# A change to a kernel

A Trainium2 kernel in raw Bass. Each change is traced through the code before it is run; then its result is given, and at the end why.

## The kernel

This version passes the check below. Parts that the changes do not touch are left out, as marked.

~~~python
from contextlib import ExitStack
import concourse.bass as bass
from concourse import mybir
F32 = mybir.dt.float32
F32R = mybir.dt.float32r
BF16 = mybir.dt.bfloat16
F16 = mybir.dt.float16
I32 = mybir.dt.int32
U16 = mybir.dt.uint16
ALU = mybir.AluOpType
ACT = mybir.ActivationFunctionType
AX = mybir.AxisListType.X
P = 128
BANK = 512
# ... lines 15 to 25 left out
class Queue:
# ... lines 27 to 29 left out
    def after(self, *events):
        for event in events:
            if event is None:
                continue
            counter, value = event
            if self.reached.get(counter, 0) < value:
                self.reached[counter] = value
                self.steps.append(lambda e, c=counter, v=value: e.wait_ge(c.handle, v))
        return self
    def run(self, step, counter=None, by=1):
        if counter is None:
            self.steps.append(step)
            return None
        counter.value += by
        self.steps.append(lambda e: step(e).then_inc(counter.handle, by))
        return counter.now()
    def play(self, engine):
        for step in self.steps:
            step(engine)
def gnn_kernel(nc, x, src, dst, W0, attn_l, attn_r, Wres, W1, a_src1, a_dst1, b1, g1, be1, Wr1, br1,
               W2, a_src2, a_dst2, b2, g2, be2, Wr2, br2, out):
    N, D = x.shape
    E = src.shape[0]
    C0 = W0.shape[0]
    H0 = D // C0
    H1, C1 = a_src1.shape
    HC = H1 * C1
    NT = (N + P - 1) // P
    KT = D // P
    KH = HC // P
# ... lines 60 to 62 left out
    rows = [min(P, N - i * P) for i in range(NT)]
    pieces = [(c, min(BANK, N - c)) for c in range(0, N, BANK)]
    pair_units = [range(i, i + 2) for i in range(0, NT, 2)]
    units = [range(0, 4), range(4, 7), range(7, NT)]
    RING = 8
    GT = 5
    GROUPS = ET // GT
    WIN = 64
    assert GROUPS * GT == ET and GROUPS % 2 == 0 and NT % 2 == 0 and (NT // 2) * WIN <= BANK
    x1_dram = nc.dram_tensor("x1_spill", (N, D), F32, kind="Internal").ap()
    base_dram = nc.dram_tensor("base_spill", (N, D), F32, kind="Internal").ap()
    with ExitStack() as ctx:
        def sbuf(name, free, dt=F32, parts=P):
            return ctx.enter_context(nc.sbuf_tensor(name, [parts] + list(free), dt))
        def counter(name):
# ... lines 78 to 93 stand in the diff
        tiny = sbuf("tiny", [1])
        ones_col = sbuf("ones_col", [1])
# ... lines 96 to 103 stand in the diff
            n = 1
            for s in shape:
                n *= s
            words = n if dt in (F32, F32R, I32) else n // 2
            ap = region[0:parts, start:start + words]
            if dt != F32:
                ap = ap.bitcast(dt)
            if len(shape) == 2:
                ap = ap.rearrange("p (a b) -> p a b", a=shape[0])
            if len(shape) == 3:
                ap = ap.rearrange("p (a b c) -> p a b c", a=shape[0], b=shape[1])
            return ap
        CT = view(R1, 0, [NT, N], U16)
# ... lines 117 to 119 left out
        def edge_view(shape, dt=F32, parts=P):
# ... lines 121 to 147 left out
        acc0 = view(R3, NT * D, [NT, D])
# ... lines 149 to 152 left out
        ring = view(R1, 0, [RING, N])
# ... lines 154 to 167 left out
        def load(name, dst_ap, src_ap, *waits):
            c = counter("dma_" + name)
            sync.after(*waits)
            return sync.run(lambda e: e.dma_start(dst_ap, src_ap), c, 16)
        def rows_in(name, tile_ap, dram, *waits):
            full = (NT - 1) * P
            a = load(name + "_full", tile_ap[:, 0:NT - 1, :],
                     dram[0:full, :].rearrange("(t p) d -> p t d", p=P), *waits)
            b = load(name + "_last", tile_ap[0:rows[-1], NT - 1, :], dram[full:N, :])
            return a, b
        def spread(vec, parts=P):
# ... lines 179 to 193 left out
        ev = pool.run(lambda e: e.memset(zeros, 0.0), c_const)
        pool.after(ev)
        pool.run(lambda e: e.affine_select(out=ident[:, :], in_=ident[:, :], compare_op=ALU.not_equal, fill=1.0,
                                           base=0, pattern=[[-1, P]], channel_multiplier=1), c_const)
# ... lines 198 to 205 left out
        c_dve = counter("dve_done")
        c_act = counter("act_done")
        c_pe = counter("pe_done")
# ... lines 209 to 217 left out
        ev = dve.run(lambda e: e.tensor_reduce(group_ends[:, 1:2], groups_f, AX, ALU.max), c_dve)
        dve.after(ev)
        ev = dve.run(lambda e: e.tensor_scalar(group_ends[:, 0:1], group_ends[:, 0:1], float(N - WIN), None, ALU.min),
                     c_dve)
# ... lines 222 to 232 left out
        ev = pe.run(lambda e: e.matmul(banks[4][0:EP, 0:GROUPS], group_ends[:, 0:1].to_broadcast([GROUPS, EP]),
                                       ident[0:GROUPS, 0:GROUPS], start=True, stop=True), c_pe)
        dve.after(ev)
        dve.run(lambda e: e.tensor_copy(base_i[:, 0:GROUPS], banks[2][0:1, 0:GROUPS]), c_dve)
        ev = dve.run(lambda e: e.tensor_reduce(widest, banks[2][0:1, P:P + GROUPS], AX, ALU.max), c_dve)
# ... lines 238 to 241 left out
        ev = dve.run(lambda e: e.tensor_copy(base_all, banks[4][0:EP, 0:GROUPS]), c_dve)
# ... lines 243 to 257 left out
        def windows_dve(e):
# ... lines 259 to 267 left out
            def add(g, half):
                e.wait_ge(c_win_sum.handle, g + 1)
                base = e.value_load(base_i[0:1, bass.ds(g, 1)], min_val=0, max_val=N - WIN)
                window = CT[:, :, bass.ds(base, WIN)].rearrange("p (b i) w -> p b i w", b=2)
                e.wait_ge(c_win_added.handle, g)
                e.tensor_tensor(window, window, psum_window(half), ALU.add).then_inc(c_win_added.handle, 1)
# ... lines 274 to 289 left out
        def all_dve(e):
            for g in range(NT // 2):
# ... lines 292 to 305 left out
                e.tensor_scalar(src_f, src_f, float(-2 * P), None, ALU.add).then_inc(c_all_kept.handle, 1)
# ... lines 307 to 315 left out
        dve.steps.append(lambda e: e.drain().then_inc(c_counted.handle, 1))
        c_counted.value = 1
        ev_counted = c_counted.now()
        def windows_pe(e, g):
# ... lines 320 to 326 left out
            for j in range(GT):
                t = g * GT + j
                e.wait_ge(c_win_hot.handle, t + 1)
                for i in range(NT):
                    at = (i % (NT // 2)) * WIN
# ... lines 332 to 378 left out
        for _ in range(3):
# ... lines 380 to 391 left out
        ev = pe.run(lambda e: e.transpose(banks[b_w][:, 2 * P:2 * P + C0], Wres_twice.rearrange("p a b -> p (a b)"),
                                          ident[0:C0, 0:C0]), c_pe)
# ... lines 394 to 406 left out
        ev = pe.run(lambda e: e.matmul(banks[b2_][:, 0:2 * H0], W0_twice.rearrange("p a b -> p (a b)"), attnT,
                                       start=True, stop=True), c_pe)
        act.after(ev)
        for half in range(2):
# ... lines 411 to 454 left out
        def mask_tile(k, ev_ln):
            m = rows[k]
            dve.after(ev_ln)
            dve.run(lambda e: e.scalar_tensor_tensor(
                out=LC[0:m, k, :], in0=LC[0:m, k, :], scalar=NO_EDGE_FACTOR, in1=LC[0:m, k, :], op0=ALU.mult,
# ... lines 460 to 466 stand in the diff
            b = k % 2
            dve.after(turned_free[b])
            act.after(ev_counted, turned_free[b])
            ev_d = dve.run(lambda e: e.tensor_copy(
                turned[b][:, 0:half_tiles, 0:m], CT[:, 0:half_tiles, k * P:k * P + m]), c_turn_dve)
            for lo, hi, n in ((half_tiles, NT - 1, P), (NT - 1, NT, rows[-1])):
                ev_a = act.run(lambda e, lo=lo, hi=hi, n=n: e.copy(
# ... lines 474 to 496 left out
        ring_free = [None] * RING
        ring_at = [0]
        turn_at = [0]
        turn_free = [count_free[0]] * 2
        col_at = [0]
        acc_free = [count_free[1]] * 4
# ... lines 503 to 547 left out
        def columns(s, unit_rows, slots, col_ap, free_evs, bias_of):
            m = rows[s]
            b = turn_at[0] % 2
            turn_at[0] += 1
            pe.after(turn_free[b])
            w = 0
            stretch = {}
            for (slot, ev_s), (h, i) in zip(slots, unit_rows):
                pe.after(ev_s)
                n = rows[i]
                ev = pe.run(lambda e, slot=slot, n=n, w=w: e.transpose(
                    turn_banks[b][0:m, w:w + n], ring[0:n, slot, s * P:s * P + m], ident[0:n, 0:n]), c_pe)
                stretch[h] = stretch.get(h, (w, w))[0], w + n
                w += n
            if s == NT - 1:
                for slot, _ in slots:
                    ring_free[slot] = ev
            act.after(ev, *free_evs)
            for h, (lo, hi) in stretch.items():
                turn_free[b] = act.run(lambda e, h=h, lo=lo, hi=hi: e.activation(
                    col_ap[0:m, lo:hi], turn_banks[b][0:m, lo:hi], ACT.Exp, bias=bias_of(h)), c_act)
# ... lines 569 to 579 stand in the diff
                n = self.att_slope.shape[2]
                dve.run(lambda e: e.tensor_scalar(self.att_slope, att[:, :, 0:n], SLOPE, None, ALU.mult), c_dve)
                return dve.run(lambda e: e.tensor_scalar(self.att_rest, att[:, :, 0:n], 1.0 - SLOPE, None,
                                                         ALU.mult), c_dve)
        junk_written = [None]
        row_ready = []
        max_free = [None, None]
        def attention(net, n_heads, begin_head, column, use, finish):
            G, U = net.together, len(net.units)
            todo = [(g, u) for g in range(n_heads // G) for u in range(U)]
            made = {}
# ... lines 591 to 606 left out
            def rows_of(unit):
                g, u = unit
                return [(h, i) for h in range(g * G, (g + 1) * G) for i in net.units[u]]
            for n in range(len(todo) + 1):
                new = todo[n] if n < len(todo) else None
                old = todo[n - 1] if n else None
                plan = {}
                if new:
# ... lines 615 to 624 left out
                    def maximum(j, h, i, half=half):
                        if j == 0:
                            dve.after(max_free[half // 4])
                        edge_maximum(i, row_buf(h), row_evs[h], half + j, net.junk)
                        row_readers[h].append(junk_written[0])
# ... lines 630 to 636 stand in the diff
                    def score(j, i, half=half, state=state, new=new):
                        slot, relu_ev = state[j]
                        made[new].append((slot, score_row(i, slot, relu_ev, half + j, state["ev"])))
                        max_free[half // 4] = made[new][-1][1]
                    new_rows = list(enumerate(rows_of(new)))
                    R = len(new_rows)
                    plan = {}
                    for j, (h, i) in new_rows:
                        plan.setdefault(j, []).append(lambda j=j, h=h, i=i: maximum(j, h, i))
                    plan[R - 1].append(all_maxima)
                    for j, (h, i) in new_rows:
                        plan.setdefault(2 * j - 0.5, []).append(lambda j=j, h=h, i=i: relu(j, h, i))
                        plan.setdefault(R + j, []).append(lambda j=j, i=i: score(j, i))
                if not old:
                    for n_at, at in enumerate(sorted(plan)):
                        for step in plan[at]:
# ... lines 653 to 669 stand in the diff
        col_slot = {}
        agg_free = [None] * 2
        sum_free = [None] * 2
        sum_done = {}
        recip_read = [None]
        c_sum = counter("col_sums")
        for slot in range(RING):
# ... lines 677 to 684 left out
        def use0(unit, s, tiles):
# ... lines 686 to 690 left out
            ev, stretch = col_slot[unit, s]
# ... lines 692 to 705 left out
            before = (c - 1) % COLS0
# ... lines 707 to 727 left out
        def normalise0(unit, b, tiles, ev):
# ... lines 729 to 732 left out
            at = 0
# ... lines 734 to 754 left out
            for j, i in enumerate(tiles):
                for k in range(2):
                    n = rows[i]
                    dst_ap = acc0[0:n, i, (2 * g + k) * C0:(2 * g + k + 1) * C0]
                    ev = dve.run(lambda e, j=j, k=k, n=n, dst_ap=dst_ap: e.scalar_tensor_tensor(
                        out=dst_ap, in0=ob[0:n, j * P + k * C0:j * P + (k + 1) * C0],
                        scalar=recip[0:n, 2 * j + k:2 * j + k + 1], in1=dst_ap, op0=ALU.mult, op1=ALU.add), c_dve)
            acc_free[2 + b] = recip_read[0] = ev
            acc0_done[0] = ev
# ... lines 764 to 778 stand in the diff
            pool.after(ev)
            return pool.run(lambda e: e.tensor_tensor(rstd[0:m, i:i + 1], rstd[0:m, i:i + 1], minus_half[0:m, :],
                                                      ALU.pow), c_pool_rstd)
        norm_ready = {}
        acc0_done = [None]
        def load_x0(i):
            if i < NT:
                ev_x0[i] = load(f"x0_{i}", x0[0:rows[i], i % X0, :], x[i * P:i * P + rows[i], :], x0_read.get(i - X0),
                                ev_rhs)
        def first_sum(i):
            m = rows[i]
            tile = acc0[0:m, i, :]
            dve.after(acc0_done[0], ev_x0[i])
# ... lines 792 to 798 stand in the diff
            dve.after(norm_ready[i])
            ev_x1.append(dve.run(lambda e: e.tensor_scalar(
                tile, tile, moments[0:m, i, 0:1], rstd[0:m, i:i + 1], ALU.subtract, ALU.mult), c_dve))
            ev_spill.append(load(f"x1_out_{i}", x1_dram[i * P:i * P + m, :], tile, ev_x1[-1]))
        W1_first = view(R1, 0, [KT, C1])
        a1_first = [view(R1, KT * C1 + s * C1, [C1]) for s in range(2)]
        w1_ev = {}
        def load_first_weights():
            free = [ring_free[s] for s in range(2)]
# ... lines 808 to 818 left out
        attention(net0, H0, begin0, column0, use0, finish0)
        for step in late0.pop(3):
            step()
        ev_attn0_dve = c_dve.now()
        for s in sorted(late0):
            for step in late0[s]:
# ... lines 825 to 831 stand in the diff
                    turn_at[0] += 1
                    pe.after(turn_free[b])
                    for i in range(c // P, (c + w + P - 1) // P):
# ... lines 835 to 841 stand in the diff
                            dst_ap[:, k, c:c + w], turn_banks[b][:, 0:w]), c_dve)
                    else:
                        act.after(ev, *free_evs)
# ... lines 845 to 851 stand in the diff
        dve.after(ev)
        for i in range(NT):
            m = rows[i]
            block = LC[0:m, i, i * P:i * P + m]
            ev = dve.run(lambda e, m=m, b=block: e.tensor_tensor(b, b, off_diag[0:m, 0:m], ALU.mult), c_dve)
            dve.after(ev)
# ... lines 858 to 879 stand in the diff
        def begin1(h, i):
            if i == 0 and h:
                w1_ev[h] = [
                    load(f"w1_{h}", W1h, W1[:, h * C1:(h + 1) * C1].rearrange("(k p) c -> p k c", p=P),
                         *ev_spill, *ev_x1T, w1_free[0]),
                    load(f"a1s_{h}", a1_b[0], spread(a_src1[h]), vec_free[0]),
                    load(f"a1d_{h}", a1_b[1], spread(a_dst1[h]))]
            weights = W1h if h else W1_first
            a1 = a1_b if h else a1_first
            k = h % 2
            m = rows[i]
            b = misc_at[0] % 2
            misc_at[0] += 1
            pe.after(*ev_x1T, *w1_ev[h], misc_free[b])
            for kk in range(KT):
# ... lines 895 to 907 stand in the diff
                return
            if h:
                w1_free[0] = c_pe.now()
                vec_free[0] = ev
            dve.after(ev)
            for part, factor in ((net1.att_slope, SLOPE), (net1.att_rest, 1.0 - SLOPE)):
                ev = dve.run(lambda e, p=part, f=factor: e.tensor_scalar(
# ... lines 915 to 939 stand in the diff
        def finish1(unit, tiles):
            h, u = unit
            if u == 0:
                ev_b1[h] = load(f"b1_{h}", b1_b, spread(b1[h * C1:(h + 1) * C1]), b1_free[0])
# ... lines 944 to 950 stand in the diff
                n = rows[i]
                ev = dve.run(lambda e, j=j, n=n: e.reciprocal(recip[0:n, j:j + 1], recip[0:n, j:j + 1]), c_dve)
# ... lines 953 to 999 stand in the diff
            m = rows[i]
            pair = (i % 2) * 2
            pe.after(*ev_wr1, ev_v[0], *ev_or, acc_free[pair], acc_free[pair + 1])
            for half in range(2):
                cols = slice(half * BANK, (half + 1) * BANK)
                for k in range(KT):
                    pe.run(lambda e, k=k, m=m, i=i, cols=cols, b=pair + half: e.matmul(
                        acc_banks[b][0:m, :], x1T[:, k, i * P:i * P + m], Wr1_k[k][:, cols],
# ... lines 1008 to 1027 stand in the diff
        h1T = view(R3, 0, [KH, N])
        tail = KH * N
        a2_b = [view(R3, tail + s * D, [D]) for s in range(2)]
        x1_back = [view(R3, tail + (2 + s) * D, [D]) for s in range(2)]
        junk2_at = 2 * NT * D - (N // 2 + 1 + 2 * NT)
        junk2 = view(R3, junk2_at, [N], BF16)
        att_slope2 = view(R3, junk2_at + N // 2 + 1, [NT, 2])
        assert tail + 5 * D <= junk2_at
        br2_row = rowbuf[:, 0, 0:D]
        ones2 = rowbuf[:, 0, D:D + P]
        XL2 = D + 2
        xl2 = view(R2, 0, [NT, XL2])
# ... lines 1040 to 1050 stand in the diff
        ev_wr2 = [load(f"wr2_{k}", Wr2_k[k], Wr2[k * P:(k + 1) * P, :], ev_wr1_done, ev_h1[-1])
# ... lines 1052 to 1058 stand in the diff
        ev_att2 = None
        for i in range(NT):
            m = rows[i]
            pair = (i % 2) * 2
            pe.after(*ev_w2, *ev_h1T, acc_free[pair], acc_free[pair + 1])
            for half, (c, w) in enumerate(halves):
                for k in range(KH):
# ... lines 1066 to 1086 left out
        def base_stage():
            for i in range(NT):
                m = rows[i]
                pair = (i % 2) * 2
# ... lines 1091 to 1102 left out
                for half, (c, w) in enumerate(halves):
                    ev = dve.run(lambda e, m=m, s=s, c=c, w=w, b=pair + half: e.tensor_tensor(
                        x1_back[s][0:m, c:c + w], acc_banks[b][0:m, 0:w], x1_back[s][0:m, c:c + w], ALU.add), c_dve)
                acc_free[pair] = acc_free[pair + 1] = ev
                x1_back_free[s] = load(f"base_{i}", base_dram[i * P:i * P + m, :], x1_back[s][0:m, :], ev)
                ev_base.append(x1_back_free[s])
            ev_wr2_done = c_pe.now()
            act.after(ev_wr2_done)
            for b in range(RING - RING2, first_slot):
# ... lines 1112 to 1126 stand in the diff
        BASE_TILES = (RING - RING2) * N // D - 2
        base_sb = view(R1, 0, [BASE_TILES, D])
        ev_bl, base_read = {}, {}
        def load_base(i, *waits):
            if i < NT:
                ev_bl[i] = load(f"base_in_{i}", base_sb[0:rows[i], i % BASE_TILES, :],
                                base_dram[i * P:i * P + rows[i], :], ev_base[i], base_read.get(i - BASE_TILES), *waits)
        vecs2 = view(R2, vec2_at, [2, D])
        assert vec2_at + 3 * D <= NT * HC
        ev_v2 = [load(f"vec2_{n}", vecs2[:, n, :], spread(v), *ev_h1T) for n, v in enumerate((b2, g2))]
# ... lines 1137 to 1143 stand in the diff
        y_free = [col_free[2]] * 4
        c_out = []
        def split_features(i):
            m = rows[i]
            ev = act.run(lambda e: e.copy(xl2_hi[0:m, i, :], xl2[0:m, i, :]), c_act)
# ... lines 1149 to 1151 left out
        def rows2(u):
            tiles = pair_units[u]
# ... lines 1154 to 1160 left out
            for j, i in enumerate(tiles):
                slot = RING - RING2 + ring_at[0] % RING2
# ... lines 1163 to 1167 left out
        def column2(u, s):
            unit_rows, slots = [(0, i) for i in pair_units[u]], made2[u]
# ... lines 1170 to 1173 left out
            free = [cols2_free[c]] if c in cols2_free else ev_base
            ev, stretch = columns(s, unit_rows, slots, exp2[:, b, :], [exp2_free[b], *free],
                                  lambda h: att_slope2[0:m, s, 0:1])
            w = stretch[0][1]
            act.after(ev)
# ... lines 1179 to 1187 stand in the diff
            n, m = rows[pair_units[u][j]], rows[s]
            pair = 2 * j
            place, *evs = col_ready[u, s]
            pe.after(*evs, xl2_split[s])
            if s == 0:
                pe.after(acc_free[pair], acc_free[pair + 1])
# ... lines 1194 to 1200 left out
        def divide2(u, j, ev):
            i = pair_units[u][j]
            n = rows[i]
            pair = 2 * j
# ... lines 1205 to 1208 left out
            ev = dve.run(lambda e: e.tensor_scalar(
                r, acc_banks[pair + 1][0:n, D - BANK:D - BANK + 1], 1e-16, None, ALU.add), c_dve)
            dve.after(ev)
            ev = dve.run(lambda e: e.reciprocal(r, r), c_dve)
            dve.after(ev)
            for half, (c, w) in enumerate(halves):
                ev = dve.run(lambda e, c=c, w=w, b=pair + half: e.scalar_tensor_tensor(
# ... lines 1216 to 1222 stand in the diff
                dve.after(ev)
                evs.append(dve.run(lambda e, n=n, i=i, y=y: e.scalar_tensor_tensor(
                    out=y, in0=y, scalar=moments[0:n, i, 0:1], in1=vecs2[0:n, 1, :], op0=ALU.subtract,
                    op1=ALU.mult), c_dve))
            for k, (i, n, y, _, place) in enumerate(ready):
                dve.after(evs[k], ev_bl[i])
                evs[k] = base_read[i] = dve.run(lambda e, n=n, i=i, y=y: e.scalar_tensor_tensor(
                    out=y, in0=y, scalar=rstd[0:n, i:i + 1], in1=base_sb[0:n, i % BASE_TILES, :], op0=ALU.mult,
# ... lines 1231 to 1237 stand in the diff
                    y, y, moments[0:n, i, 0:1], rstd[0:n, i:i + 1], ALU.subtract, ALU.mult), c_dve)
                y_free[place] = load(f"out_{i}", out[i * P:i * P + n, :], y, ev)
                c_out.append(y_free[place])
        net2 = Net(1, pair_units, att_slope2, view(R1, RING * N, [NT, 2]), None, None, None, junk2, RING2)
        act.after(net2.scale_terms(ev_att2))
# ... lines 1243 to 1266 left out
        def _(e):
            sync.play(e)
        @block.tensor
        def _(e):
            pe.play(e)
        @block.scalar
        def _(e):
            act.play(e)
        @block.vector
        def _(e):
            dve.play(e)
        @block.gpsimd
        def _(e):
# ... lines 1280 to 1284 left out
def kernel(**inputs):
# ... lines 1286 to 1291 left out
    for name in _INS:
        a = _np.ascontiguousarray(inputs[name])
        arrays[f"in_{name}_dram"] = a
        args.append(nc.dram_tensor(f"in_{name}_dram", a.shape, _mybir.dt.from_np(a.dtype), kind="ExternalInput").ap())
# ... lines 1296 to 1299 left out
~~~

## The check

Each version is built for the chip and then run in the instruction-level simulator with its race detector on. The run must end, and the outputs must be finite and agree with the reference within bounds. A version can fail by a data race, a semaphore race, a deadlock, NaN or inf, wrong values, a read of memory that it has not written, or a refusal by the build. The simulator fills memory that was never written with NaN and refuses most reads of bytes that still belong to an earlier tile.

## Change 1, to the kernel above

~~~diff
--- before.py
+++ after.py
@@ -78,16 +78,14 @@
             return Counter(ctx.enter_context(nc.semaphore(name)))
         LC = sbuf("LC", [NT, N])
         LC2 = LC[:, :, :].rearrange("p a b -> p (a b)")
-        R1 = sbuf("R1", [RING * N + NT * 2 * H0])
         rowbuf = sbuf("rowbuf", [2, N])
-        colbuf = sbuf("colbuf", [3, BANK])
         ident = sbuf("ident", [P])
         off_diag = sbuf("off_diag", [P])
         att = sbuf("att", [NT, 2 * H0])
         diag_count = sbuf("diag_count", [NT])
         diag_ln = sbuf("diag_ln", [NT])
         row_max = sbuf("row_max", [RING])
-        stats = sbuf("stats", [2, 12])
+        stats = sbuf("stats", [2, 6 * H1])
         moments = sbuf("moments", [NT, 2])
         rstd = sbuf("rstd", [NT])
         minus_half = sbuf("minus_half", [1])
@@ -96,8 +94,29 @@
         recip = sbuf("recip", [8])
         psum = ctx.enter_context(nc.psum_tensor("psum", [P, 8, BANK], F32))
         regions = ctx.enter_context(ExitStack())
-        R2 = regions.enter_context(nc.sbuf_tensor("R2", [P, NT * HC], F32))
-        R3 = regions.enter_context(nc.sbuf_tensor("R3", [P, 2 * NT * D], F32))
+        region_at = {}
+        def region(name, words):
+            words = (words + 7) // 8 * 8
+            region_at[name] = sum(region_words)
+            region_words.append(words)
+            return regions.enter_context(nc.sbuf_tensor(name, [P, words], F32))
+        region_words = []
+        colbuf = region("colbuf", 3 * BANK)
+        R1 = region("R1", RING * N + NT * 2 * H0)
+        R2 = region("R2", NT * HC + 2 * NT)
+        R3 = region("R3", 2 * NT * D)
+        def overlay(stack, *places):
+            made, at = [], 0
+            for n, (name, reg, start, shape) in enumerate(places):
+                start += region_at[reg]
+                assert start % 8 == 0 and start >= at
+                if start > at:
+                    stack.enter_context(nc.sbuf_tensor(f"{name}_before", [P, start - at], F32))
+                words = (shape[0] * shape[1] + 7) // 8 * 8
+                t = stack.enter_context(nc.sbuf_tensor(name, [P, words], F32R))
+                made.append(t[:, 0:shape[0] * shape[1]].rearrange("p (a b) -> p a b", a=shape[0]))
+                at = start + words
+            return made
         banks = [psum[:, b, :] for b in range(8)]
         turn_banks, misc_banks, acc_banks = banks[0:2], banks[2:4], banks[4:8]
         def view(region, start, shape, dt=F32, parts=P):
@@ -460,7 +479,7 @@
                 op1=ALU.min), c_dve)
             dve.after(ev_diag)
             return dve.run(lambda e: e.tensor_tensor_reduce(
-                colbuf[0:m, 0, 0:m], CT[0:m, k, k * P:k * P + m], ident[0:m, 0:m], 1.0, 0.0, ALU.mult, ALU.add,
+                colbuf[0:m, 0:m], CT[0:m, k, k * P:k * P + m], ident[0:m, 0:m], 1.0, 0.0, ALU.mult, ALU.add,
                 diag_count[0:m, k:k + 1]), c_dve)
         def widen(k):
             m = rows[k]
@@ -569,11 +588,12 @@
             return turn_free[b], stretch
         class Net:
             def __init__(self, together, units, att_slope, att_rest, src_col, dst_col, row_bufs, junk, ring_slots,
-                         two_first=False, first_slot=0):
+                         two_first=False, ahead=1):
                 self.together, self.units = together, units
                 self.att_slope, self.att_rest, self.src_col, self.dst_col = att_slope, att_rest, src_col, dst_col
                 self.row_bufs, self.junk = row_bufs, junk
-                self.ring_slots, self.first_slot = ring_slots, first_slot
+                self.ring_slots = ring_slots
+                self.ahead = ahead
                 self.two_first = two_first
             def scale_terms(self, *evs):
                 dve.after(*evs)
@@ -630,7 +650,7 @@
                     def all_maxima(g=g, u=u, half=half, state=state):
                         state["ev"] = unit_maxima(net.units[u], half, net.dst_col(g * G), net)
                     def relu(j, h, i, state=state):
-                        slot = net.first_slot + ring_at[0] % net.ring_slots
+                        slot = ring_at[0] % net.ring_slots
                         ring_at[0] += 1
                         state[j] = slot, relu_row(i, row_buf(h), row_evs[h], net.dst_col(h), slot, net)
                         row_readers[h].append(state[j][1])
@@ -653,17 +673,19 @@
                             step()
                         if net.two_first and n_at < NT:
                             begin_head(1, n_at)
-                    column(new, 0, rows_of(new), made[new])
+                    for t in range(net.ahead):
+                        column(new, t, rows_of(new), made[new])
                     continue
                 for s in range(NT):
                     for at in (s - 0.5, s):
                         for step in plan.get(at, []):
                             step()
                     beside(old, s)
-                    if s + 1 < NT:
-                        column(old, s + 1, rows_of(old), made[old])
+                    t = s + net.ahead
+                    if t < NT:
+                        column(old, t, rows_of(old), made[old])
                     elif new:
-                        column(new, 0, rows_of(new), made[new])
+                        column(new, t - NT, rows_of(new), made[new])
                     use(old, s, net.units[old[1]])
                 finish(old, net.units[old[1]])
         col_free0 = [()] * COLS0
@@ -764,15 +786,16 @@
         c_pool_rstd = counter("rstd")
         ev_x0, x0_read, ev_x1, ev_spill = {}, {}, [], []
         stats_read = [None, None]
-        def norm_stats(i, ap, width, waits=()):
+        def halves_of(ap):
+            return [ap[:, 0:D // 2], ap[:, D // 2:D]]
+        def norm_stats(i, parts, waits=()):
             m = rows[i]
-            half = width // 2
             b = i % 2
             dve.after(*waits, stats_read[b])
-            dve.run(lambda e: e.bn_stats(stats[0:m, b, 0:6], ap[:, 0:half]))
-            ev = dve.run(lambda e: e.bn_stats(stats[0:m, b, 6:12], ap[:, half:width]), c_dve)
+            for n, part in enumerate(parts):
+                ev = dve.run(lambda e, n=n, part=part: e.bn_stats(stats[0:m, b, 6 * n:6 * n + 6], part), c_dve)
             dve.after(ev)
-            ev = stats_read[b] = dve.run(lambda e: e.bn_aggr(moments[0:m, i, :], stats[0:m, b, :]), c_dve)
+            ev = stats_read[b] = dve.run(lambda e: e.bn_aggr(moments[0:m, i, :], stats[0:m, b, 0:6 * len(parts)]), c_dve)
             dve.after(ev)
             ev = dve.run(lambda e: e.tensor_scalar(rstd[0:m, i:i + 1], moments[0:m, i, 1:2], LN_EPS, None, ALU.add),
                          c_dve)
@@ -792,7 +815,7 @@
             ev = x0_read[i] = dve.run(lambda e: e.scalar_tensor_tensor(
                 out=tile, in0=tile, scalar=0.0, in1=x0[0:m, i % X0, :], op0=ALU.max, op1=ALU.add), c_dve)
             load_x0(i + X0)
-            norm_ready[i] = norm_stats(i, tile, D, [ev])
+            norm_ready[i] = norm_stats(i, halves_of(tile), [ev])
         def first_norm(i):
             m = rows[i]
             tile = acc0[0:m, i, :]
@@ -825,7 +848,7 @@
                 step()
         ev_attn0_pe = c_pe.now()
         x1T = view(R3, 0, [KT, N])
-        def transpose_rows(src_ap, dst_ap, n_k, tile_evs, free_evs, shared):
+        def transpose_rows(src_of, dst_ap, n_k, tile_evs, free_evs, shared):
             for c, w in pieces:
                 for k in range(n_k):
                     b = turn_at[0] % 2
@@ -835,7 +858,7 @@
                         pe.after(tile_evs[i])
                         ev = pe.run(lambda e, b=b, c=c, i=i, k=k: e.transpose(
                             turn_banks[b][:, i * P - c:i * P - c + rows[i]],
-                            src_ap[0:rows[i], i, k * P:(k + 1) * P], ident[0:rows[i], 0:rows[i]]), c_pe)
+                            src_of(i, k), ident[0:rows[i], 0:rows[i]]), c_pe)
                     if b and shared:
                         dve.after(ev, *free_evs)
                         turn_free[b] = dve.run(lambda e, b=b, c=c, w=w, k=k: e.tensor_copy(
@@ -845,7 +868,7 @@
                         turn_free[b] = act.run(lambda e, b=b, c=c, w=w, k=k: e.copy(
                             dst_ap[:, k, c:c + w], turn_banks[b][:, 0:w]), c_act)
             return list(turn_free)
-        ev_x1T = transpose_rows(acc0, x1T, KT, ev_x1, [ev_attn0_pe, ev_attn0_dve], shared=False)
+        ev_x1T = transpose_rows(lambda i, k: acc0[0:rows[i], i, k * P:(k + 1) * P], x1T, KT, ev_x1, [ev_attn0_pe, ev_attn0_dve], shared=False)
         act.run(lambda e: e.activation(diag_ln[:, 0:NT - 1], diag_count[:, 0:NT - 1], ACT.Ln, bias=2.0, scale=2.0))
         ev = act.run(lambda e: e.activation(diag_ln[0:rows[-1], NT - 1:NT], diag_count[0:rows[-1], NT - 1:NT],
                                             ACT.Ln, bias=2.0, scale=2.0), c_act)
@@ -858,22 +881,39 @@
             ev_LC1 = dve.run(lambda e, m=m, i=i, b=block: e.scalar_tensor_tensor(
                 out=b, in0=ident[0:m, 0:m], scalar=diag_ln[0:m, i:i + 1], in1=b, op0=ALU.mult, op1=ALU.add), c_dve)
         col_free = [None] * 3
-        XL = NT * (C1 + 1)
+        XL1 = C1 + 2
+        XLW = NT * XL1 + 4
         base = NT * D
-        xl = [view(R3, base + b * XL, [NT, C1 + 1]) for b in range(2)]
-        W1h = view(R3, base + 2 * XL, [KT, C1])
-        h_buf = view(R2, 0, [NT, HC])
-        vec_at = base + 2 * XL + KT * C1
+        W1h = view(R3, base + 2 * XLW, [KT, C1])
+        h_buf = view(R2, 0, [H1, NT, C1])
+        vec_at = base + 2 * XLW + KT * C1
         a1_b = [view(R3, vec_at + s * C1, [C1]) for s in range(2)]
         b1_b = view(R3, vec_at + 2 * C1, [C1])
-        assert vec_at + 3 * C1 + NT * 2 * H1 <= 2 * NT * D
-        ring_junk = view(R1, (RING - 1) * N, [N])
-        pool.after(*ev_spill, *ev_x1T)
-        c_ones1 = counter("xl_ones")
+        assert vec_at + 3 * C1 + NT * 2 * H1 <= 2 * NT * D and (H1 - 1) * NT * C1 + XLW <= R2.shape[1]
+        assert XLW % 8 == 0 and H1 % 2 == 0
+        RING1, W2N, COLS1 = 4, len(pair_units[0]) * P, 3
+        junk1 = view(R1, RING1 * N, [N], BF16)
+        exp1_at = RING1 * N + N // 2 + 7
+        exp1 = view(R1, exp1_at, [2, W2N])
+        lo_at = exp1_at + 2 * W2N
+        assert lo_at % 8 == 0 and lo_at + XLW + HC <= RING * N
+        regions.close()
+        with ExitStack() as layer1:
+            cols1_hi, cols1_lo, xl_lo_odd, xl_lo_even, xl_hi_even, xl_hi_odd = overlay(
+                layer1, ("cols1_hi", "colbuf", 0, [COLS1, W2N]), ("cols1_lo", "colbuf", COLS1 * W2N, [COLS1, W2N]),
+                ("xl_lo_odd", "R1", lo_at, [NT, XL1]), ("xl_lo_even", "R2", (H1 - 1) * NT * C1, [NT, XL1]),
+                ("xl_hi_even", "R3", base, [NT, XL1]), ("xl_hi_odd", "R3", base + XLW, [NT, XL1]))
+        xl_hi, xl_lo = [xl_hi_even, xl_hi_odd], [xl_lo_even, xl_lo_odd]
+        ones_pairs = ones_col[:, :].unsqueeze(2).to_broadcast([P, NT, 2])
+        act.after(*ev_spill, *ev_x1T)
+        dve.after(*ev_spill, *ev_x1T)
         for b in range(2):
-            ev_ones1 = pool.run(lambda e, b=b: e.memset(xl[b][:, :, C1:C1 + 1], 1.0), c_ones1)
+            ev_ones_hi = act.run(lambda e, b=b: e.copy(xl_hi[b][:, :, C1:XL1], ones_pairs), c_act)
+            ev_ones_lo = dve.run(lambda e, b=b: e.tensor_tensor(xl_lo[b][:, :, C1:XL1], ones_pairs, ones_pairs,
+                                                                ALU.subtract), c_dve)
         w1_free = [None]
-        xl_free = [None] * 4
+        xl_free = [None] * H1
+        xl_ready = {}
         vec_free = [None]
         b1_free = [None]
         ev_b1 = {}
@@ -895,13 +935,17 @@
                 ev = pe.run(lambda e, kk=kk: e.matmul(
                     misc_banks[b][0:m, 0:C1], x1T[:, kk, i * P:i * P + m], weights[:, kk, :],
                     start=(kk == 0), stop=(kk == KT - 1)), c_pe)
-            dve.after(ev, xl_free[h - 2] if h >= 2 else None, ev_ones1)
-            ev = dve.run(lambda e: e.tensor_copy(xl[k][0:m, i, 0:C1], misc_banks[b][0:m, 0:C1]), c_dve)
-            dve.after(ev, *w1_ev[h])
+            before = xl_free[h - 2] if h >= 2 else None
+            act.after(ev, before)
+            ev_hi = act.run(lambda e: e.copy(xl_hi[k][0:m, i, 0:C1], misc_banks[b][0:m, 0:C1]), c_act)
+            dve.after(ev_hi, before, *w1_ev[h])
+            ev = dve.run(lambda e: e.tensor_tensor(xl_lo[k][0:m, i, 0:C1], misc_banks[b][0:m, 0:C1],
+                                                   xl_hi[k][0:m, i, 0:C1].bitcast(F32), ALU.subtract), c_dve)
+            xl_ready[h] = ev
             for s in range(2):
                 dve.after(ev)
                 ev = dve.run(lambda e, s=s: e.tensor_tensor_reduce(
-                    misc_banks[b][0:m, C1:2 * C1], xl[k][0:m, i, 0:C1], a1[s][0:m, :], 1.0, 0.0, ALU.mult,
+                    misc_banks[b][0:m, C1:2 * C1], misc_banks[b][0:m, 0:C1], a1[s][0:m, :], 1.0, 0.0, ALU.mult,
                     ALU.add, att[0:m, i, 2 * h + s:2 * h + s + 1]), c_dve)
             misc_free[b] = ev
             if i < NT - 1:
@@ -915,25 +959,39 @@
                     p[:, :, 2 * h:2 * h + 2], att[:, :, 2 * h:2 * h + 2], f, None, ALU.mult), c_dve)
             act.after(ev)
             row_ready[:] = [ev]
+        exp1_free = [None, None]
+        c_rest = counter("exp_rest")
         def column1(unit, s, unit_rows, slots):
-            c = col_at[0] % 3
+            c = col_at[0] % COLS1
+            b = col_at[0] % 2
             col_at[0] += 1
-            ev, _ = columns(s, unit_rows, slots, colbuf[:, c, :], [col_free[c]],
-                            lambda h: net1.att_slope[0:rows[s], s, 2 * h:2 * h + 1])
-            col_slot[unit, s] = c, ev
+            m = rows[s]
+            ev, stretch = columns(s, unit_rows, slots, exp1[:, b, :], [exp1_free[b]],
+                                  lambda h: net1.att_slope[0:m, s, 2 * h:2 * h + 1])
+            w = max(hi for _, hi in stretch.values())
+            act.after(ev, col_free[c])
+            ev_hi = act.run(lambda e: e.copy(cols1_hi[0:m, c, 0:w], exp1[0:m, b, 0:w]), c_act)
+            pool.after(ev_hi, col_free[c])
+            ev_lo = exp1_free[b] = pool.run(lambda e: e.tensor_tensor(
+                cols1_lo[0:m, c, 0:w], exp1[0:m, b, 0:w], cols1_hi[0:m, c, 0:w].bitcast(F32), ALU.subtract), c_rest)
+            col_slot[unit, s] = c, ev_hi, ev_lo
+        def acc1(unit, j):
+            return 2 * ((unit[0] * len(pair_units) + unit[1]) % 2) + j
         def use1(unit, s, tiles):
             h, u = unit
-            c, ev = col_slot[unit, s]
+            c, *evs = col_slot[unit, s]
             m = rows[s]
             at = 0
+            pe.after(*evs, xl_ready[h])
             for j, i in enumerate(tiles):
+                a = acc1(unit, j)
                 if s == 0:
-                    pe.after(acc_free[j])
-                pe.after(ev)
+                    pe.after(acc_free[a])
                 n = rows[i]
-                col_free[c] = pe.run(lambda e, j=j, n=n, at=at: e.matmul(
-                    acc_banks[j][0:n, 0:C1 + 1], colbuf[0:m, c, at:at + n], xl[h % 2][0:m, s, :],
-                    start=(s == 0), stop=(s == NT - 1)), c_pe)
+                for step, (col, xs) in enumerate(((cols1_hi, xl_hi), (cols1_hi, xl_lo), (cols1_lo, xl_hi))):
+                    col_free[c] = pe.run(lambda e, a=a, n=n, at=at, step=step, col=col, xs=xs: e.matmul(
+                        acc_banks[a][0:n, 0:XL1], col[0:m, c, at:at + n], xs[h % 2][0:m, s, :],
+                        start=(s == 0 and step == 0), stop=(s == NT - 1 and step == 2)), c_pe)
                 at += n
             if s == NT - 1:
                 xl_free[h] = col_free[c]
@@ -944,7 +1002,7 @@
             dve.after(c_pe.now(), ev_b1[h], recip_read[0])
             for j, i in enumerate(tiles):
                 n = rows[i]
-                ev = dve.run(lambda e, j=j, n=n: e.tensor_scalar(recip[0:n, j:j + 1], acc_banks[j][0:n, C1:C1 + 1],
+                ev = dve.run(lambda e, j=j, n=n: e.tensor_scalar(recip[0:n, j:j + 1], acc_banks[acc1(unit, j)][0:n, C1:C1 + 1],
                                                                  1e-16, None, ALU.add), c_dve)
             dve.after(ev)
             for j, i in enumerate(tiles):
@@ -953,47 +1011,50 @@
             dve.after(ev)
             for j, i in enumerate(tiles):
                 n = rows[i]
-                acc_free[j] = dve.run(lambda e, j=j, n=n, i=i: e.scalar_tensor_tensor(
-                    out=h_buf[0:n, i, h * C1:(h + 1) * C1], in0=acc_banks[j][0:n, 0:C1], scalar=recip[0:n, j:j + 1],
+                acc_free[acc1(unit, j)] = dve.run(lambda e, j=j, n=n, i=i: e.scalar_tensor_tensor(
+                    out=h_buf[0:n, h, i, :], in0=acc_banks[acc1(unit, j)][0:n, 0:C1], scalar=recip[0:n, j:j + 1],
                     in1=b1_b[0:n, :], op0=ALU.mult, op1=ALU.add), c_dve)
-            b1_free[0] = recip_read[0] = acc_free[len(tiles) - 1]
+            b1_free[0] = recip_read[0] = acc_free[acc1(unit, len(tiles) - 1)]
             if h == H1 - 1:
                 for i in tiles:
-                    h_norm[i] = norm_stats(i, h_buf[0:rows[i], i, :], HC, [recip_read[0]])
-            if unit == (H1 - 1, len(units) - 2):
+                    h_norm[i] = norm_stats(i, [h_buf[0:rows[i], k, i, :] for k in range(H1)], [recip_read[0]])
+            if unit == (H1 - 1, len(pair_units) - 2):
                 load_residual_weights()
-        last_slots = len(units[-1])
-        ring_at[0] = (RING - 1 - last_slots - (H1 * NT - last_slots)) % (RING - 1)
-        Wr1_k = [view(R1, k * HC, [HC]) for k in range(KT - 2)] + [view(R1, (RING - 1) * N, [HC]),
-                                                                    view(R3, base + 2 * XL, [HC])]
-        br1_row = view(R3, base + 2 * XL + HC, [HC])
+        ring_at[0] = 0
+        slots_free = 2
+        wr1_at = [0, HC, RING * N - HC]
+        wr1_late_at = [slots_free * N + 4, slots_free * N + 4 + HC]
+        WR1_EARLY = len(wr1_at) + 1
+        Wr1_k = [view(R1, at, [HC]) for at in wr1_at] + [view(R3, base + 2 * XLW, [HC])]
+        Wr1_k += [view(R1, at, [HC]) for at in wr1_late_at]
+        br1_row = view(R3, base + 2 * XLW + HC, [HC])
         vecs1 = view(R3, base, [2, HC])
         ones_row = view(R3, base + 2 * HC, [P])
-        assert (KT - 2) * HC <= (RING - 1 - last_slots) * N and HC <= N and 2 * HC + P <= XL and H1 % 2 == 0
-        assert 2 * HC <= KT * C1 + 2 * C1
+        assert len(Wr1_k) == KT and 2 * HC <= slots_free * N and wr1_late_at[-1] + HC <= RING1 * N
+        assert 2 * HC + P <= XLW and 2 * HC <= KT * C1 + 2 * C1 and H1 * NT % RING1 == 0
         h_norm, ev_wr1, ev_v, ev_or = {}, [], [], []
         def load_residual_weights():
-            free = [ring_free[s] for s in range(RING - 1 - last_slots)] + [junk_written[0]]
-            for k in range(KT - 1):
+            free = [ring_free[s] for s in range(slots_free)] + [w1_free[0], vec_free[0]]
+            for k in range(WR1_EARLY):
                 ev_wr1.append(load(f"wr1_{k}", Wr1_k[k], Wr1[k * P:(k + 1) * P, :], *free))
-            ev_wr1.append(load(f"wr1_{KT - 1}", Wr1_k[KT - 1], Wr1[(KT - 1) * P:KT * P, :], w1_free[0], vec_free[0]))
             ev_v.extend([load("br1", br1_row, spread(br1)),
                          load("g1", vecs1[:, 0, :], spread(g1), xl_free[H1 - 2]),
                          load("be1", vecs1[:, 1, :], spread(be1))])
             pool.after(xl_free[H1 - 2])
             ev_or.append(pool.run(lambda e: e.memset(ones_row, 1.0), counter("ones_row")))
         dve.after(ev_LC1)
-        net1 = Net(1, units, view(R3, vec_at + 3 * C1, [NT, 2 * H1]), view(R1, RING * N, [NT, 2 * H1]),
-                   lambda h: 2 * h, lambda h: 2 * h + 1, [rowbuf[:, 0, :], rowbuf[:, 1, :]], ring_junk, RING - 1,
-                   two_first=True)
+        net1 = Net(1, pair_units, view(R3, vec_at + 3 * C1, [NT, 2 * H1]), view(R1, RING * N, [NT, 2 * H1]),
+                   lambda h: 2 * h, lambda h: 2 * h + 1, [rowbuf[:, 0, :], rowbuf[:, 1, :]], junk1, RING1,
+                   two_first=True, ahead=2)
         attention(net1, H1, begin1, column1, use1, finish1)
         ev_attn1 = c_dve.now()
         ev_attn1_pe = c_pe.now()
+        ev_wr1 += [load(f"wr1_{k}", Wr1_k[k], Wr1[k * P:(k + 1) * P, :], ev_attn1, ev_attn1_pe)
+                   for k in range(WR1_EARLY, KT)]
         W2_EARLY = 5
-        w2_at = [(KT - 2) * HC] + [(RING - 1 - last_slots) * N + k * D for k in range(W2_EARLY - 1)]
-        w2_at += [k * D for k in range(KH - W2_EARLY)]
+        w2_at = [RING1 * N + k * D for k in range(W2_EARLY)] + [k * D for k in range(KH - W2_EARLY)]
         W2_k = [view(R1, at, [D]) for at in w2_at]
-        assert w2_at[0] + D <= w2_at[1] and w2_at[W2_EARLY - 1] + D <= (RING - 1) * N
+        assert w2_at[W2_EARLY - 1] + D <= wr1_at[2]
         ev_w2 = [load(f"w2_{k}", W2_k[k], W2[k * P:(k + 1) * P, :], ev_attn1, ev_attn1_pe) for k in range(W2_EARLY)]
         ev_h1 = []
         for i in range(NT):
@@ -1008,20 +1069,21 @@
                         start=(k == 0), stop=False))
                 ev = pe.run(lambda e, m=m, cols=cols, b=pair + half: e.matmul(
                     acc_banks[b][0:m, :], ones_row[0:1, 0:m], br1_row[0:1, cols], start=False, stop=True), c_pe)
-            hi = h_buf[0:m, i, :]
+            hi = h_buf[0:m, :, i, :]
+            by_head = [vecs1[0:m, n, :].rearrange("p (h c) -> p h c", h=H1) for n in range(2)]
             dve.after(h_norm[i], *ev_v)
-            e1 = dve.run(lambda e, m=m, i=i, hi=hi: e.scalar_tensor_tensor(
-                out=hi, in0=hi, scalar=moments[0:m, i, 0:1], in1=vecs1[0:m, 0, :], op0=ALU.subtract, op1=ALU.mult),
+            e1 = dve.run(lambda e, m=m, i=i, hi=hi, by_head=by_head: e.scalar_tensor_tensor(
+                out=hi, in0=hi, scalar=moments[0:m, i, 0:1], in1=by_head[0], op0=ALU.subtract, op1=ALU.mult),
                 c_dve)
             dve.after(e1)
-            e1 = dve.run(lambda e, m=m, i=i, hi=hi: e.scalar_tensor_tensor(
-                out=hi, in0=hi, scalar=rstd[0:m, i:i + 1], in1=vecs1[0:m, 1, :], op0=ALU.mult, op1=ALU.add), c_dve)
+            e1 = dve.run(lambda e, m=m, i=i, hi=hi, by_head=by_head: e.scalar_tensor_tensor(
+                out=hi, in0=hi, scalar=rstd[0:m, i:i + 1], in1=by_head[1], op0=ALU.mult, op1=ALU.add), c_dve)
             dve.after(e1, ev)
             for half in range(2):
-                cols = slice(half * BANK, (half + 1) * BANK)
-                e1 = dve.run(lambda e, m=m, hi=hi, cols=cols, b=pair + half: e.scalar_tensor_tensor(
-                    out=hi[:, cols], in0=hi[:, cols], scalar=0.0, in1=acc_banks[b][0:m, :], op0=ALU.max,
-                    op1=ALU.add), c_dve)
+                heads = slice(half * H1 // 2, (half + 1) * H1 // 2)
+                e1 = dve.run(lambda e, m=m, hi=hi, heads=heads, b=pair + half: e.scalar_tensor_tensor(
+                    out=hi[:, heads, :], in0=hi[:, heads, :], scalar=0.0,
+                    in1=acc_banks[b][0:m, :].rearrange("p (h c) -> p h c", h=H1 // 2), op0=ALU.max, op1=ALU.add), c_dve)
             acc_free[pair] = acc_free[pair + 1] = e1
             ev_h1.append(e1)
         ev_wr1_done = c_pe.now()
@@ -1040,11 +1102,10 @@
         vec2_at = NT * XL2
         RING2 = 4
         first_slot = RING - 2
-        wr2_at = [(KH - W2_EARLY) * D + k * D for k in range(2)] + [k * D for k in range(KH - W2_EARLY)]
-        wr2_at += [w2_at[0] + k * D for k in range(2)]
+        wr2_at = [(KH - W2_EARLY + k) * D for k in range(3)] + [k * D for k in range(KH - W2_EARLY)] + [w2_at[0]]
         Wr2_k = [view(R3, tail + 4 * D, [D])] + [view(R1, at, [D]) for at in wr2_at]
-        WR2_EARLY = 3
-        assert wr2_at[1] + D <= w2_at[0] and wr2_at[-1] + D <= first_slot * N and len(Wr2_k) == KH
+        WR2_EARLY = 4
+        assert wr2_at[2] + D <= w2_at[0] and wr2_at[-1] + D <= first_slot * N and len(Wr2_k) == KH
         ev_w2 += [load(f"w2_{k}", W2_k[k], W2[k * P:(k + 1) * P, :], ev_wr1_done) for k in range(W2_EARLY, KH)]
         ev_a2 = [load("a2s", a2_b[0], spread(a_src2[0]), ev_h1[-1], ev_wr1_done),
                  load("a2d", a2_b[1], spread(a_dst2[0])), load("br2", br2_row, spread(br2))]
@@ -1052,7 +1113,7 @@
                   for k in range(WR2_EARLY)]
         pool.after(ev_h1[-1], ev_wr1_done)
         ev_or2 = pool.run(lambda e: e.memset(ones2, 1.0), counter("ones_row2"))
-        ev_h1T = transpose_rows(h_buf, h1T, KH, ev_h1, [ev_h1[-1]], shared=True)
+        ev_h1T = transpose_rows(lambda i, k: h_buf[0:rows[i], k * P // C1, i, k * P % C1:k * P % C1 + P], h1T, KH, ev_h1, [ev_h1[-1]], shared=True)
         pool.after(*ev_h1T)
         ev_ones2 = pool.run(lambda e: e.memset(xl2[:, :, D:XL2], 1.0), counter("xl2_ones"))
         halves = [(0, BANK), (BANK, D - BANK)]
@@ -1112,15 +1173,11 @@
                 ring_free[b] = ev_wr2_done
             for i in range(BASE_TILES):
                 load_base(i, ev_wr2_done)
-        W2N = len(pair_units[0]) * P
-        regions.close()
-        xl2_lo = sbuf("xl2_lo", [NT, XL2], F32R)
-        sbuf("r2_rest", [NT * HC - NT * XL2])
-        xl2_hi = sbuf("xl2_hi", [NT, XL2], F32R)
+        cols_at = (NT * XL2 + 7) // 8 * 8
+        xl2_lo, xl2_hi, cols_hi, cols_lo = overlay(
+            ctx, ("xl2_lo", "R2", 0, [NT, XL2]), ("xl2_hi", "R3", 0, [NT, XL2]),
+            ("cols_hi", "R3", cols_at, [NT + 1, W2N]), ("cols_lo", "R3", cols_at + (NT + 1) * W2N, [NT + 1, W2N]))
         xl2_split = []
-        cols_at = NT * XL2
-        cols_hi = sbuf("cols_hi", [NT + 1, W2N], F32R)
-        cols_lo = sbuf("cols_lo", [NT + 1, W2N], F32R)
         assert cols_at + 2 * (NT + 1) * W2N <= junk2_at
         exp2 = rowbuf[:, 0, 0:2 * W2N].rearrange("p (a b) -> p a b", a=2)
         exp2_free = [None, None]
@@ -1137,7 +1194,7 @@
         for b in range(first_slot, RING):
             ring_free[b] = ev_w2_done
         ring_at[0] = RING2 - 2
-        y_bufs = [colbuf[:, :, :].rearrange("p a b -> p (a b)")[:, j * D:(j + 1) * D] for j in range(2)]
+        y_bufs = [view(colbuf, j * D, [D]) for j in range(2)]
         y_bufs += [view(R1, (BASE_TILES + j) * D, [D]) for j in range(2)]
         cols2_free = {}
         col2_at = [0]
@@ -1179,9 +1236,8 @@
             ev_hi = act.run(lambda e: e.copy(cols_hi[0:m, c, 0:w], exp2[0:m, b, 0:w]), c_act)
             pool.after(ev_hi, *free)
             ev_lo = exp2_free[b] = pool.run(lambda e: e.tensor_tensor(
-                cols_lo[0:m, c, 0:w], exp2[0:m, b, 0:w], cols_hi[0:m, c, 0:w].bitcast(F32), ALU.subtract), c_lo)
+                cols_lo[0:m, c, 0:w], exp2[0:m, b, 0:w], cols_hi[0:m, c, 0:w].bitcast(F32), ALU.subtract), c_rest)
             col_ready[u, s] = c, ev_hi, ev_lo
-        c_lo = counter("exp_rest")
         col_ready = {}
         halves2 = [(0, BANK), (BANK, XL2 - BANK)]
         def product2(u, s, j, at):
@@ -1216,7 +1272,7 @@
                     out=y[:, c:c + w], in0=acc_banks[b][0:n, 0:w], scalar=r, in1=vecs2[0:n, 0, c:c + w],
                     op0=ALU.mult, op1=ALU.add), c_dve)
             acc_free[pair] = acc_free[pair + 1] = ev
-            return i, n, y, norm_stats(i, y, D, [ev]), k
+            return i, n, y, norm_stats(i, halves_of(y), [ev]), k
         def finish2(ready):
             evs = []
             for i, n, y, ev, _ in ready:
@@ -1231,7 +1287,7 @@
                     op1=ALU.add), c_dve)
                 load_base(i + BASE_TILES)
             for k, (i, n, y, _, place) in enumerate(ready):
-                evs[k] = norm_stats(i, y, D, [evs[k]])
+                evs[k] = norm_stats(i, halves_of(y), [evs[k]])
             for k, (i, n, y, _, place) in enumerate(ready):
                 dve.after(evs[k])
                 ev = dve.run(lambda e, n=n, i=i, y=y: e.tensor_scalar(
~~~

### Trace

1. The hunks in order:
- Allocation: `colbuf` and `R1` become flat members of `regions`, `R2` gains 2*NT words, `stats` becomes [2, 6*H1], and `overlay` is added.
- `mask_tile` uses flat `colbuf`.
- `Net` loses `first_slot` and gains `ahead`; `relu` takes its slot from `ring_at % ring_slots`.
- `attention` makes columns `ahead` steps early.
- `norm_stats` takes a list of parts; `transpose_rows` takes a function.
- Layer 1 memory: F32R overlays `cols1_*` and `xl_*`, `h_buf` by head, `junk1`, `exp1`, and ones/zero columns from ACT and DVE.
- `begin1` makes hi/lo features and counts `xl_ready`.
- `column1`, `use1`, `finish1`: three products, banks through `acc1`.
- Residual weights, `w2_at`, `wr2_at` move; net1 uses `pair_units`, `RING1 = 4`, `ahead=2`.
- Layer 2: `overlay(ctx, ...)`, `y_bufs`, `c_rest` for `c_lo`.

2. Sizes. The printed constants fit NT=10, D=768, HC=1024, KT=6, KH=8. `2 * HC <= KT * C1 + 2 * C1` suggests C1=256, H1=4. N=1250 satisfies the alignment assert on `lo_at`: 5000+625+7+512=6144, a multiple of 8. These values are inferred, since the input sizes are not printed.

3. Do the overlays meet anything live? XLW=10*258+4=2584. In R3 `xl_hi_even` is 7680 to 10264, the odd one ends at 12848, `W1h` ends at 14384, the vectors at 15152, `att_slope` at 15232, and the limit is 15360. In R1 the ring is 0 to 5000, junk ends at 5625, `exp1` is 5632 to 6144, and `xl_lo_odd` is 6144 to 8728. In R2 `xl_lo_even` is 7680 to 10264, the end of the rounded region. Every start is a multiple of 8, so the asserts hold.

4. `xl_lo_even` shares bytes with `h_buf` of head 3. Can head 3 be written while head 2 is read? `finish1` has `dve.after(c_pe.now(), ...)`, after all head 2 products. The Trainium skill's TensorE page states that MATMULs complete in program order, which closes this.

5. Old bytes under the overlays: `acc0` is read by spills and transposes, and `act.after(*ev_spill, *ev_x1T)` and the DVE twin stand before the ones/zero writes. `exp1_free[b]` is the Pool event, and Pool waits on `ev_hi`, so both readers are covered.

6. Columns with `ahead=2`: the prologue makes 0 and 1; at s=0 column 2 is made before use 0, so three are live and COLS1=3. Column 3 waits `col_free[0]`, set by use 0. At s=8 and 9 the next unit's columns 0 and 1 are made; its last score stands at key R+1=3, so its slots exist. Ring: two slots per unit, four in all, and a unit reuses those of the unit two before it, freed at its column 9. No cycle appears.

7. Operands: ACT, DVE and Pool write the F32R halves; Pool touches only SBUF. `xl_lo` has one PSUM input and one SBUF input. Products are 258 columns wide, inside one bank. `acc1` alternates bank pairs and each s=0 product waits `acc_free[a]`.

8. Residual weights: unit 18, (3,3), uses slots 0 and 1, so the early rows at 0 to 2048 wait on the right slots. The late rows 2504 to 4552 wait for the end of attention. W2 early reaches 8840, below 8976.

9. `two_first` is kept while `units` becomes `pair_units`. Does the startup loop still begin all of head 1? The line is `if net.two_first and n_at < NT: begin_head(1, n_at)`, once per distinct key of `plan`. Before, R=4: keys -0.5, 0, 1, 1.5, 2, 3, 3.5, 4, 5, 5.5, 6, 7, which is 12, so tiles 0 to 9 were begun. Now R=2: maxima at 0 and 1, relus at -0.5 and 1.5, scores at 2 and 3. Six keys, so only `begin_head(1, 0)` to `begin_head(1, 5)` are called here. Tiles 6 to 9 of head 1 are not begun by this loop.

10. Could `beside` supply them? Its body is left out. In the passing version this loop covered all ten tiles, so `beside` had no need to begin head 1; no printed line catches up. This remains an unseen point.

11. What follows from the missing calls? `begin1` returns for i < NT-1 before `w1_free[0] = c_pe.now()` and `vec_free[0] = ev`. With i ending at 5, both remain None. `begin1(2, 0)` then loads the next W1 slice into the same `W1h` with waits `*ev_spill, *ev_x1T, w1_free[0]`, and the last is None. The `w1_1` DMA write and the PE reads of `W1h` for head 1 are thus unordered with the `w1_2` write. Nothing in the printed sync waits between them covers this: `b1_0` waits on `b1_free[0]`, still None. The Trainium skill's DMA page says two DMAs are ordered only by waiting on the completion semaphore.

12. Further effects: `att` columns of head 1 for tiles 6 to 9 keep layer 0 values, `att_slope` of head 1 is never scaled, and `use1` reads `xl_hi[1]` and `xl_lo[1]` at s=6 to 9 unwritten under those names. These are met later in time than the weight load, which can issue near the start of layer 1.

13. Weighing: spaces, column ring and overlays close. The startup count of 6 against 10 does not, on the printed lines. Its earliest consequence is the unguarded reload of `W1h`; stale features and wrong values stand behind it. The forecast is a data race, with the unseen body of `beside` as the main doubt.

Verdict before the run: it fails with a data race (chance of passing: 35 in 100).

### Result

The version failed with a data race.

~~~text
RaceCondition: Single-core race (core 0)
WRITE(R3) without proper synchronization with prior op WRITE(R3) that updates dma_w1_1 to 16, but this WRITE only waited on dma_w1_1 >= 0. Both are SDMA packets (numbered per (queue, engine) ring, over the whole run, in the order their producers registered them): prior is packets on HWDGE queue of SP (qSPDynamicHW) engines 0,1,2,3,4,5,6,7,8,9,10,11,12,13,14,15 (#36 on engine 0); current is packets on HWDGE queue of SP (qSPDynamicHW) engines 0,1,2,3,4,5,6,7,8,9,10,11,12,13,14,15 (#40 on engine 0): same ring (engine 0), but no packet from #36 up to (not including) #40 carries DMB or WB, and a bi [cut]
Prior Instruction I-119 :  SP DMACopy wait:S[act_done]>=879 out=[dt.float32@R3_set+12848:[[15360, 128], [256, 6], [1, 256]]] in=[dt.float32@in_L1_gnn_W1_dram_set+256:[[1024, 128], [131072, 6], [1, 256]]] queue=qSPDynamicHW mode=Copy oob_is_err=True cce_op=AluOpType.bypass single_packet=False ant_dge_precooked=True  update:S[dma_w1_1]+=16
Current Instruction I-123 :  SP DMACopy out=[dt.float32@R3_set+12848:[[15360, 128], [256, 6], [1, 256]]] in=[dt.float32@in_L1_gnn_W1_dram_set+512:[[1024, 128], [131072, 6], [1, 256]]] queue=qSPDynamicHW mode=Copy oob_is_err=True cce_op=AluOpType.bypass single_packet=False ant_dge_precooked=True  update:S[dma_w1_2]+=16
~~~

## Trying a fix

Steps 9 to 11 found this fault. I-119 is the `w1_1` load and I-123 the `w1_2` load, both into R3 at 12848, which is `W1h`. The current write waited only on `dma_w1_1 >= 0`, as `w1_free[0]` was None. The message is cut after "and a bi".

~~~diff
--- before.py
+++ after.py
@@ -674,4 +674,6 @@
                         if net.two_first and n_at < NT:
                             begin_head(1, n_at)
+                    for n_at in range(len(plan), NT if net.two_first else 0):
+                        begin_head(1, n_at)
                     for t in range(net.ahead):
                         column(new, t, rows_of(new), made[new])
~~~

The plan has six keys, so the added loop begins tiles 6 to 9 of head 1 before the first columns. Tile 9 then sets `w1_free[0]` and `vec_free[0]`, scales head 1's terms and completes its features. No space or ring count changes. The four extra tiles reuse the misc banks behind `misc_free`. The doubt is the left-out `beside`: with five units per head it may begin head 2 at another point, before `xl_free[0]` is set. Chance of passing: 77 in 100.

The patched version passed the check.

The pass confirms that the six-key loop was the fault and that the left-out `beside` tolerates the added calls; the patched version was not run on a chip. The patch cures it: tiles 6 to 9 of head 1 are now begun, and no wait is loosened. The printed lines show no second place to mend.

## Why change 1 failed

The rule is that a buffer's free event must be recorded before the next load into that buffer takes it as a wait, unless another wait already orders that load, because `after` skips None. It comes from `Queue.after` and from the last-tile branch of `begin1`. Four rows in the first unit gave 12 keys of `plan` and protected the kernel before the change.

A chip would be harmed. The Trainium skill's DMA page orders two DMAs only by waiting on the first one's completion semaphore, and PE could read mixed weights of heads 1 and 2. The skipped tiles would also leave head 1 incomplete on any schedule (not run).

The trace in hindsight. The forecast was right. Step 9 decided it by counting six keys against 12, and step 11 carried that to the unguarded reload of `W1h`, the very pair in the message. The message confirms the row of 15360, six blocks of 256 and, by the row of 1024 in `W1`, HC=1024. Step 10 rested on the left-out body of `beside`; the message shows that nothing there set `w1_free[0]` in time, and the patched version passes with only the missing calls added. N=1250 in step 2 was inferred and stays unconfirmed. The further effect in step 12, on tiles 6 to 9 of head 1, has the same cause and stands in the failing code (not run to that point); the patched version does not have it.

To carry over. When a change alters a count that also drives other calls, as the rows per unit set the number of plan steps here, recount those calls, and check that the last-tile branch that publishes a buffer's free event is still reached before the next load into that buffer.
